# A change to a kernel

A Trainium2 kernel in raw Bass. Each change is traced through the code before it is run; then its result is given, and at the end why.

## The inputs

The reference program's inputs, by name, type and shape:

~~~text
x: float32 [8, 512, 256]
cond_256: float32 [8, 64]
cond_64: float32 [8, 64]
mask_SxS_bk1: bool [512, 512]
L0_cond_Wq: float32 [256, 256]
L0_cond_Wk: float32 [256, 256]
L0_cond_Wv: float32 [256, 256]
L0_cond_Wo: float32 [256, 256]
L0_cond_rms_scale: float32 [256]
L0_cond_Wc: float32 [512, 64]
L0_cond_bc: float32 [512]
L1_cond_rms_w: float32 [256]
L1_cond_wg_W: float32 [256, 8]
L1_cond_wg_b: float32 [8]
L1_cond_gg_W: float32 [64, 8]
L1_cond_gg_b: float32 [8]
L1_cond_W1: float32 [8, 256, 512]
L1_cond_b1: float32 [8, 512]
L1_cond_W2: float32 [8, 512, 512]
L1_cond_b2: float32 [8, 512]
L1_cond_W3: float32 [8, 512, 256]
L1_cond_b3: float32 [8, 256]
L2_cond_input_basis: float32 [64, 256]
L2_cond_mode_to_rank: float32 [64, 64]
L2_cond_output_basis: float32 [64, 256]
L3_cond_q_right: float32 [4, 64]
L3_cond_spectral_gate: float32 [1, 1, 1, 64]
~~~

## The kernel

This version passes the check below. Parts that the changes do not touch are left out, as marked.

~~~python
import numpy as np
from contextlib import ExitStack
import concourse.bass as bass
import concourse.mybir as mybir
F32 = mybir.dt.float32
F32R = mybir.dt.float32r
BF16 = mybir.dt.bfloat16
U8 = mybir.dt.uint8
I32 = mybir.dt.int32
U32 = mybir.dt.uint32
ALU = mybir.AluOpType
ACT = mybir.ActivationFunctionType
AX = mybir.AxisListType
P = 128
B, S, E = 8, 512, 256
H = 16
D = E // H
C = 64
NX = 8
M = 512
KT = E // P
ST = S // P
NT = B * ST
GH = 4
NG = H // GH
GROUPS = B * NG
# ... lines 27 to 31 left out
TW = 256
TT = TW // P
TOPK = 2
NTILES = B * S * TOPK // TW + NX - 1
# ... lines 36 to 38 left out
RW = E + 2
KB = 64
# ... lines 41 to 49 stand in the diff
        for event in events:
            n += step
            self.value[event] = n
    def at(self, event):
        return self.sem, self.value[event]
class Count:
    def __init__(self, sem, stages):
        self.sem, self.value, self.n, total = sem, {}, 0, 0
        for stage, steps in stages:
            total += steps
            self.value[stage] = total
    def at(self, stage, before=0):
        return self.sem, self.value[stage] - before
# ... lines 63 to 65 left out
    def wait_ge(self, sem, value):
        if value > self.seen.get(sem.name, 0):
            self.seen[sem.name] = value
            self.engine.wait_ge(sem, value)
def chain(b, out):
    last = b == B - 1
    out.append(("residual", b))
    for _ in range(0 if last else 6):
        yield
    out.append(("normalised", b))
    for _ in range(0 if last else 8):
# ... lines 77 to 85 left out
    for _ in range(0 if last else 4):
# ... lines 87 to 105 left out
    for _ in range(0 if last else 4):
# ... lines 107 to 158 left out
def attention_order(out, side):
# ... lines 160 to 166 left out
    def work_off():
        step = todo.pop(0)
        if step[0] == "chain":
            chains.append(chain(step[1], out))
        else:
# ... lines 172 to 177 stand in the diff
            todo += project_steps(b + 1)
# ... lines 179 to 184 left out
        for k in range(ST):
# ... lines 186 to 197 left out
            if k == 1 and 0 <= i - 3 < GROUPS:
# ... lines 199 to 204 stand in the diff
    while todo:
        work_off()
    for rest in chains:
        for n, _ in enumerate(rest):
# ... lines 209 to 266 stand in the diff
            out.append(("turn", j + 2))
    add_output(NTILES - 1, TT - 1)
# ... lines 269 to 287 left out
def _build(nc, ctx, d, out):
    V, A, G, T = nc.vector, nc.scalar, nc.gpsimd, nc.tensor
    first, second, third = [], [], []
# ... lines 291 to 306 left out
    order = first + second + third
    phase = ExitStack()
    def sb(name, shape, dt=F32):
        return phase.enter_context(nc.sbuf_tensor(name, shape, dt))
    def lasting(name, shape, dt=F32):
        return ctx.enter_context(nc.sbuf_tensor(name, shape, dt))
# ... lines 313 to 329 stand in the diff
    xw = [sb(f"xw{i}", [P, ST, RW]) for i in range(TOPK)]
    x1T = sb("x1T", [P, KT, S])
    wg = sb("wg", [P, KT, NX])
    rmsw = sb("rmsw", [P, KT])
# ... lines 334 to 341 stand in the diff
    logits = sb("logits", [P, ST + 1, NX])
# ... lines 343 to 346 left out
    tbi = sb("tbi", [P, NX], I32)
# ... lines 348 to 353 stand in the diff
    mneg = sb("mneg", [P, 2, ST, S], BF16)
    most = sb("most", [P, ST, S], BF16)
    xT = [sb(f"xT{i}", [P, KT, S]) for i in range(2)]
# ... lines 357 to 364 stand in the diff
    rowmax = [sb(f"rowmax{i}", [P, GH, ST]) for i in range(2)]
# ... lines 366 to 372 stand in the diff
    osb = sb("osb", [P, ST, E])
# ... lines 374 to 377 left out
    wc = sb("wc", [C + 1, 2 * E])
# ... lines 379 to 410 stand in the diff
    def signal(name, events, step=1):
        return Signal(sem(name), events, step)
    def of(name):
        return stages(order, name)
# ... lines 415 to 429 left out
    multiplied = [signal(f"multiplied{n}", of(f"layer{n}")) for n in (1, 2, 3)]
# ... lines 431 to 439 left out
    x1T_ready = signal("x1T_ready", of("turn_x1"))
    logits_ready = signal("logits_ready", of("gate"))
    gate_exped = signal("gate_exped", of("gate_exp"))
    ranks_ready = signal("ranks_ready", of("place"))
# ... lines 444 to 451 stand in the diff
    x2T_high = signal("x2T_high", of("turn_x2"))
# ... lines 453 to 457 left out
    normal = Count(sem("normal"), [(at, 3 + at[0] % 2) for at in of("normalise")])
    squares = Count(sem("squares"), [(s, 4 if s[0] == "residual" else 1) for s in order if s[0] in ("residual", "square_x1")])
    scaled = Count(sem("scaled"), [(at, ST) for at in of("normalised")])
    PICKS = {"gate_max": 1, "gate_norm": 2, "pick": 2, "picked": 2, "index": 1}
    gate_dve = Count(sem("gate_dve"), [(s, PICKS[s[0]]) for s in order if s[0] in PICKS])
# ... lines 463 to 465 left out
    MATRIX = {"gram": 2, "eliminate": 3, "orthogonalise": 1 + 1 + 4 * BETA + 5, "norm": 3, "root": 1 + 4 * BETA, "unit": 1,
# ... lines 467 to 475 stand in the diff
    summed = signal("summed", of("last"))
# ... lines 477 to 479 left out
    max_split = Count(sem("max_split"), [(at, 5) for at in of("split_maxima")])
# ... lines 481 to 487 stand in the diff
    dma_cond, dma_wo, dma_small, dma_pad = sem("dma_cond"), sem("dma_wo"), sem("dma_small"), sem("dma_pad")
# ... lines 489 to 492 left out
    dma_mrow = [sem(f"dma_mrow{i}") for i in range(2)]
# ... lines 494 to 509 stand in the diff
    misc_users = [s for s in first if s[0] in misc_stages]
    misc_place = {s: n for n, s in enumerate(misc_users)}
# ... lines 512 to 518 left out
    outs_place = {at: n for n, at in enumerate(of("layer3"))}
    def evicted(step):
        name, *at = step
        at = tuple(at)
# ... lines 523 to 529 stand in the diff
        return bank[6 + n % 2], n >= 2 and evicted(misc_users[n - 2])
    def turns_bank(step):
        n = turns_place[step]
        return bank[6 + n % 2], n >= 2 and evicted(turns_users[n - 2])
    def side_bank(step):
        return misc_bank(step) if step in misc_place else turns_bank(step)
    def hidden_bank(step):
        n = hidden_place[step]
# ... lines 538 to 548 stand in the diff
        return col_scored.at((b * NG + NG - 1, ST - 1, GH - 1))
    def weighed_all(gi):
        return weighed.at((gi, ST - 1))
    n_rev, n_base, n_tok, n_lost, n_tile = 0, NX, 2 * NX, 2 * NX + NT, 2 * NX + NT + 1
    rev, first_row = flts[:, n_rev:n_rev + NX], flts[:, n_base:n_base + NX]
# ... lines 554 to 566 left out
        for _ in range(BETA):
# ... lines 568 to 587 left out
    def attention_done(queue):
        queue.wait_ge(*max_found.at((LAST_GROUP, GH - 1, ST - 1)))
        queue.wait_ge(*weighed_all(LAST_GROUP))
        queue.wait_ge(*normal.at((LAST_GROUP,)))
        queue.wait_ge(*counted.at((B - 1,)))
        queue.wait_ge(*gate_pool.at(("index", B - 1, TOPK - 1)))
        queue.wait_ge(tables, N_TABLE)
        for k in range(TOPK):
            queue.wait_ge(dma_scatter[k], 16 * ST * B)
        queue.wait_ge(dma_x1, 16 * B)
# ... lines 598 to 603 stand in the diff
        def load_x(b):
            if b >= 2:
                sp.wait_ge(*v_projected.at((b - 2, ST - 1)))
            start(xT[b % 2][:, :, :], xT_dram[:, b * S:(b + 1) * S].rearrange("(k p) s -> p k s", p=P)).then_inc(dma_x[b % 2], 16)
        def load_xin(b):
            if b >= 2:
                sp.wait_ge(*rooted.at(("normalised", b - 2)))
                sp.wait_ge(*rows_second.at((b - 2,)))
# ... lines 612 to 619 left out
        for name, *at in first:
# ... lines 621 to 656 left out
            elif name == "prepare":
                sp.wait_ge(constants_made, CONSTANTS)
                start(routed[NULL_ROW:NULL_ROW + TW, :].rearrange("(t p) c -> p t c", p=P), empty[:, :, :]).then_inc(dma_pad, 16)
                start(x2_dram[B * S:, :].rearrange("(t p) c -> p t c", p=P), empty[:, :, 0:E]).then_inc(dma_pad, 16)
            elif name == "maxima_rows":
                gi, = at
                b = gi // NG
                sp.wait_ge(*max_rows.at((gi,)))
                if b >= 2:
                    sp.wait_ge(*last_col(b - 2))
# ... lines 667 to 672 stand in the diff
            elif name == "normalised":
                b, = at
                sp.wait_ge(*rooted.at(("normalised", b)))
                start(x2_dram[b * S:(b + 1) * S, :].rearrange("(j p) e -> p j e", p=P), xw[0][:, :, 0:E]).then_inc(dma_x1, 16)
                if b + 2 < B:
                    load_xin(b + 2)
        sp.wait_ge(tables, N_TABLE)
        sp.wait_ge(dma_small, 16 * N_SMALL)
# ... lines 681 to 700 stand in the diff
                if j >= NS:
                    sp.wait_ge(dma_add, 16 * TT * (j - NS + 1))
# ... lines 703 to 714 stand in the diff
                start(scratch[1][:, E:E + QD], d["gate"].unsqueeze(0).to_broadcast([P, QD])).then_inc(dma_quat, 16)
            elif name == "fetch_x2":
                b, = at
                sp.wait_ge(dma_add, 16 * TT * NTILES)
                sp.wait_ge(*matrix.at(("basis_done",)))
                if b >= NL:
                    sp.wait_ge(*summed.at((b - NL, ST - 1)))
                start(x2b[b % NL][:, :, :], x2_dram[b * S:(b + 1) * S, :].rearrange("(j p) e -> p j e", p=P)).then_inc(dma_x2[b % NL], 16)
# ... lines 723 to 728 left out
    def tensor_program(engine):
        pe = Queue(engine)
        def take(bank_and_signal):
            ps, freed = bank_and_signal
# ... lines 733 to 735 left out
        def products(ps, weights, factors):
            for k, (w, x) in enumerate(zip(weights, factors)):
                for n, (p, q) in enumerate(((0, 0), (0, 1), (1, 0))):
                    product = T.matmul(ps, w[p], x[q], start=(k == 0 and n == 0), stop=(k == len(weights) - 1 and n == 2))
            return product
# ... lines 741 to 765 left out
        for step in first:
# ... lines 767 to 883 left out
        for step in second:
            name, *at = step
            if name == "turn":
                j, = at
                ps = take(turns_bank(step))
                pe.wait_ge(dma_rows[j % NS], 16 * (j // NS + 1))
                for k in range(KT):
                    for tt in range(TT):
                        product = T.transpose(ps[:, k * TW + tt * P:k * TW + (tt + 1) * P],
                                              rows[j % NS][:, tt, k * P:(k + 1) * P], ident[:, :])
                product.then_inc(rows_turned.sem, 1)
# ... lines 895 to 925 stand in the diff
            name, *at = step
            if name == "turn_x2":
                b, k = at
                ps = take(turns_bank(step))
                pe.wait_ge(dma_x2[b % NL], 16 * (b // NL + 1))
# ... lines 931 to 941 left out
    def scalar_program(engine):
        act = Queue(engine)
        for step in first:
            name, *at = step
            if name == "project":
                b, qk, half = at
                n = project_place[b, qk, half]
                ps, _ = misc_bank(step)
# ... lines 950 to 955 left out
            elif name == "project_v":
                b, st = at
                ps, _ = misc_bank(step)
# ... lines 959 to 963 left out
            elif name == "prepare":
                act.wait_ge(dma_cond, 16 * N_COND)
                A.activation(condw[:, 1], condw[:, 0], ACT.Exp, scale=-1.0).then_inc(cond_exped.sem, 1)
            elif name == "modulation":
                b, = at
                ps, _ = misc_bank(step)
                act.wait_ge(*modulated.at((b,)))
# ... lines 971 to 976 stand in the diff
                act.wait_ge(*max_turned.at((gi,)))
                if gi >= 2:
                    act.wait_ge(dma_mrow[gi % 2], 16 * GH * (gi // 2))
                A.activation(mrow[gi % 2][:, :], ps[0:GH * PARTS, :], ACT.Copy).then_inc(max_rows.sem, 1)
# ... lines 981 to 987 left out
            elif name == "project_o":
                b, st = at
                ps, _ = misc_bank(step)
# ... lines 991 to 997 left out
            elif name == "turn_x1":
                b, k = at
                ps, _ = misc_bank(step)
# ... lines 1001 to 1004 left out
            elif name == "logits":
                b, = at
                ps, _ = misc_bank(("gate", b))
# ... lines 1008 to 1016 left out
            elif name == "ranks":
                b, = at
                ps, _ = misc_bank(("place", b))
# ... lines 1020 to 1026 left out
        for x in range(0, NX, 2):
            row = nc.scalar.value_load(table[0:1, 2 * NTILES + x:2 * NTILES + x + 1], min_val=0, max_val=NULL_ROW - TW)
            nc.scalar.dma_start(routed[bass.ds(row, TW), :].rearrange("(t p) c -> p t c", p=P), empty[:, :, :]).then_inc(pads_scalar, 16)
        attention_done(act)
        for step in second:
            name, *at = step
            if name == "turn":
# ... lines 1034 to 1061 stand in the diff
                A.activation(yout[j % 2][:, tt], yout[j % 2][:, tt], ACT.Copy,
                             scale=rows[j % NS][:, tt, E:E + 1]).then_inc(y_scaled.sem, 1)
            elif name == "mixed":
                b, = at
                ps, _ = side_bank(step)
# ... lines 1067 to 1070 left out
        for step in third:
            name, *at = step
            if name == "turn_x2":
                b, k = at
                ps, _ = turns_bank(step)
# ... lines 1076 to 1087 left out
    def vector_program(engine):
# ... lines 1089 to 1100 left out
        def side_stage(step):
# ... lines 1102 to 1105 left out
            gate, norm = scratch[1][:, E:E + QD], scratch[1][:, E + QD:E + 2 * QD]
# ... lines 1107 to 1113 left out
            if name == "gram":
                ps, _ = side_bank(step)
# ... lines 1116 to 1119 left out
            elif name == "eliminate":
                j, = at
                ps, _ = side_bank(step)
# ... lines 1123 to 1185 left out
            elif name == "combined":
                b, = at
                ps, _ = side_bank(step)
# ... lines 1189 to 1191 left out
        for step in first:
# ... lines 1193 to 1323 left out
        def v(op, *args, **kw):
            if table_n[0]:
                dve.wait_ge(tables, table_n[0])
            op(*args, **kw).then_inc(tables, 1)
            table_n[0] += 1
# ... lines 1329 to 1332 left out
        counts = run[(B - 1) % 2][:, ST, :]
# ... lines 1334 to 1338 left out
        for n, width in enumerate((1, 2, 4)):
            v(V.tensor_copy, tb[:, 2 + n, 0:width], tb[:, 1 + n, 0:width])
            v(V.tensor_tensor, tb[:, 2 + n, width:], tb[:, 1 + n, width:], tb[:, 1 + n, :NX - width], ALU.add)
        end, base = tb[:, 4], tb[:, 5]
        v(V.tensor_tensor, base, end, tb[:, 0], ALU.subtract)
        expert, left8, first_tile, chunk, used = (tv[:, n] for n in range(5))
# ... lines 1345 to 1350 left out
        v(V.tensor_tensor, chunk, tile_no, first_tile, ALU.subtract)
        v(V.tensor_scalar, used, expert, float(NX), float(TW), ALU.is_lt, ALU.mult)
# ... lines 1353 to 1393 stand in the diff
        for step in third:
# ... lines 1395 to 1404 left out
            elif name == "last":
                b, st = at
                ps, _ = hidden_bank(step)
# ... lines 1408 to 1412 left out
    def gpsimd_program(engine):
# ... lines 1414 to 1418 left out
        def constant(op, *args, **kw):
            if made[0]:
                pool.wait_ge(constants_made, made[0])
            op(*args, **kw).then_inc(constants_made, 1)
            made[0] += 1
        G.memset(ident[:, :], 0.0).then_inc(ident_made, 1)
        pool.wait_ge(ident_made, 1)
        G.affine_select(out=ident[:, :], in_=ident[:, :], compare_op=ALU.not_equal, fill=1.0, base=0, pattern=[[-1, P]],
                        channel_multiplier=1).then_inc(ident_made, 1)
        for step in first:
# ... lines 1429 to 1435 left out
            elif name == "constants":
# ... lines 1437 to 1440 left out
                constant(G.memset, condS[C:C + 1, :], 1.0)
                constant(G.iota, ints[:, n_rev:n_rev + NX], [[-1, NX]], base=NX, channel_multiplier=0)
# ... lines 1443 to 1449 stand in the diff
                constant(G.memset, ones[:, :], 1.0)
                constant(G.memset, run[1][:, ST, :], 0.0)
                constant(G.affine_select, out=upper[:, :], in_=ones[:, :], compare_op=ALU.is_gt, fill=0.0, base=0,
                         pattern=[[1, P]], channel_multiplier=-1)
                constant(G.memset, below[:, :], -1.0)
# ... lines 1455 to 1460 stand in the diff
                done = max_split.value[gi,] - 5
# ... lines 1462 to 1558 left out
                                     xw[k][:, st, :], None).then_inc(dma_scatter[k], 16)
# ... lines 1560 to 1578 stand in the diff
    block.sync(sync_program)
# ... lines 1580 to 1583 left out
def kernel(**inputs):
# ... lines 1585 to 1588 left out
    x = a["x"].reshape(B * S, E)
# ... lines 1590 to 1595 stand in the diff
        "WqT": a["L0_cond_Wq"].T, "WkT": a["L0_cond_Wk"].T, "WvT": a["L0_cond_Wv"].T, "WoT": a["L0_cond_Wo"].T,
# ... lines 1597 to 1604 stand in the diff
    }
# ... lines 1606 to 1612 left out
~~~

## The check

Each version is built for the chip and then run in the instruction-level simulator with its race detector on. The run must end, and the outputs must be finite and agree with the reference within bounds. A version can fail by a data race, a semaphore race, a deadlock, NaN or inf, wrong values, a read of memory that it has not written, or a refusal by the build. The simulator fills memory that was never written with NaN and refuses most reads of bytes that still belong to an earlier tile.

## Change 1, to the kernel above

~~~diff
--- before.py
+++ after.py
@@ -41,9 +41,14 @@
 BETA = 3
 HT = M // P
 CW = 512
-NR, NS, NL = 2, 5, 4
+NS, NL = 5, 4
 QD = E // 4
 W_COLS = ((0, KT * M), (KT * M, (KT + HT) * M), ((KT + HT) * M, (KT + HT) * M + HT * E))
+W_ALL = W_COLS[2][1]
+B_ALL = 2 * HT + E
+CHUNKS = NX * W_ALL // CW
+CHUNKS_IN_GROUP = 2
+FIRST_HALF = (NTILES + 1) // 2
 class Signal:
     def __init__(self, sem, events, step=1):
         self.sem, self.value, n = sem, {}, 0
@@ -172,6 +177,8 @@
             out.append(step)
     out.extend(project_steps(0) + value_steps(0))
     out.append(("constants",))
+    for c in range(CHUNKS_IN_GROUP):
+        out.append(("fetch_chunk", c))
     for i in range(GROUPS + 4):
         b = i // NG
         if (i == 2 or i % NG == 0 and i) and b + 1 < B:
@@ -199,6 +206,16 @@
                 out.append(("normalise", i - 3))
             if k == 2 and 0 <= i - 1 < GROUPS:
                 out.append(("maxima_rows", i - 1))
+            for c in range(CHUNKS_IN_GROUP):
+                n = (i - 2) * CHUNKS_IN_GROUP + c
+                if k == 0 and 0 <= n < CHUNKS:
+                    out.append(("split_chunk", n))
+                if k == 3 and 0 <= n < CHUNKS:
+                    out.append(("store_chunk", n))
+                    if n + CHUNKS_IN_GROUP < CHUNKS:
+                        out.append(("fetch_chunk", n + CHUNKS_IN_GROUP))
+            if k == 3 and i == GROUPS - NG // 2:
+                out.append(("first_weights",))
             for _ in range(2 if len(todo) > 12 else 1):
                 if todo:
                     work_off()
@@ -209,58 +226,51 @@
             if n % 2:
                 next(side)
 def expert_order(out, side):
-    def fetch_weights(layer, j):
+    def fetch(layer, j):
         if j < NTILES:
             out.append(("fetch_weights", layer, j))
     def fetch_rows(j):
         if j < NTILES:
             out.append(("fetch_rows", j))
-    def split(layer, j, c):
-        if j < NTILES:
-            out.append(("split", layer, j, c))
-            if (c + 1) * CW == W_COLS[layer][1] - W_COLS[layer][0]:
-                fetch_weights(layer, j + NR)
     def add_output(j, tt):
         if j >= 0:
             out.append(("add", j, tt))
             if tt == TT - 1:
                 fetch_rows(j + NS)
     fetch_rows(0)
-    for layer in (1, 2):
-        fetch_weights(layer, 0)
-    fetch_rows(1)
-    for layer in range(3):
-        fetch_weights(layer, 1)
-    for j in range(2, NS):
+    for j in range(2):
+        for layer in range(3):
+            fetch(layer, j)
+        out.append(("fetch_biases", j))
+        fetch_rows(j + 1)
+    for j in range(3, NS):
         fetch_rows(j)
     out.append(("quaternions",))
     out.append(("turn", 0))
-    split(0, 0, 0)
-    split(0, 0, 1)
     for m in range(HT):
         out.append(("layer1", 0, m))
-        split(1, 0, m)
-    for c in range(2):
-        split(2, 0, c)
-        split(0, 1, c)
+    fetch(0, 2)
     out.append(("turn", 1))
     for j in range(NTILES):
         for m in range(HT):
             out.append(("layer2", j, m))
-            split(1, j + 1, m)
             if m == 1:
                 next(side, None)
+        fetch(1, j + 2)
         add_output(j - 1, TT - 1)
         for m in range(HT):
             if j + 1 < NTILES:
                 out.append(("layer1", j + 1, m))
-            split(2 - m // 2 * 2, j + 1 + m // 2, m % 2)
             if m == 0:
                 next(side, None)
+        fetch(0, j + 3)
         for tt in range(TT):
             out.append(("layer3", j, tt))
             if tt == 0:
                 next(side, None)
+        fetch(2, j + 2)
+        if j + 2 < NTILES:
+            out.append(("fetch_biases", j + 2))
         for tt in range(TT - 1):
             add_output(j, tt)
         if j + 2 < NTILES:
@@ -313,17 +323,20 @@
     bank = [ctx.enter_context(nc.psum_tensor(f"bank{i}", [P, 512], F32)) for i in range(8)]
     ident = lasting("ident", [P, P])
     empty = lasting("empty", [P, TT, RW])
-    table = lasting("table", [P, 2 * NTILES + NX], I32)
+    table = lasting("table", [P, 3 * NTILES + NX], I32)
     mtrT = lasting("mtrT", [KB, KB])
     obm = lasting("obm", [KB, E])
     basis = lasting("basis", [KB, E])
-    quat = lasting("quat", [P, KT, E])
     cond_cols = lasting("cond_cols", [C, 2, B])
     below = lasting("below", [KB, KB])
     elim = lasting("elim", [KB, 2 * KB])
     raw = lasting("raw", [KB, 2, KB])
     pivot = lasting("pivot", [KB, 8])
-    stacks0 = [lasting(f"{n}0", [P, H, S], BF16) for n in ("qst", "kst")]
+    with nc.sbuf_tensor("stacks0", [P, 2, H, S], BF16) as stacks0:
+        pass
+    with nc.sbuf_tensor("w0_loaded", [P, 2, W_ALL], F32) as w0_loaded:
+        pass
+    w0 = lasting("w0", [P, 2, W_ALL], F32R)
     identb = sb("identb", [P, P], BF16)
     upper = sb("upper", [P, P], BF16)
     ones = sb("ones", [P, P], BF16)
@@ -334,8 +347,8 @@
     ggw = sb("ggw", [C + 2, NX])
     condR = sb("condR", [C + 2, B])
     newton = sb("newton", [P, 4, ST])
-    ints = sb("ints", [P, 2 * NX + NT + 1 + NTILES], I32)
-    flts = sb("flts", [P, 2 * NX + NT + 1 + NTILES])
+    ints = sb("ints", [P, 2 * NX + NT + 1 + 2 * FIRST_HALF], I32)
+    flts = sb("flts", [P, 2 * NX + NT + 1 + 2 * FIRST_HALF])
     gt = sb("gt", [P, 8, ST, NX])
     gs = sb("gs", [P, 8, ST])
     cnt = sb("cnt", [P, ST, NX], BF16)
@@ -348,6 +361,7 @@
     x1T_flat = x1T[:, :, :].rearrange("p k s -> p (k s)")
     tj = x1T_flat[:, 0:2 * NTILES * NX].rearrange("p (a t x) -> p a t x", a=2, x=NX)
     tv = x1T_flat[:, 2 * NTILES * NX:(2 * NX + 6) * NTILES].rearrange("p (a t) -> p a t", a=6)
+    loaded = x1T_flat[:, (2 * NX + 6) * NTILES:(2 * NX + 7) * NTILES + 2]
     wqk = sb("wqk", [P, 2, KT, E])
     wv = sb("wv", [P, KT, E])
     wo = sb("wo", [P, NG // 2, E])
@@ -357,8 +371,8 @@
     xin = [sb(f"xin{i}", [P, ST, E]) for i in range(2)]
     parts = [sb(f"parts{i}", [P, 2, PARTS, S], BF16) for i in range(2)]
     rest = [sb(f"rest{i}", [P, S]) for i in range(2)]
-    qst = [stacks0[0], sb("qst1", [P, H, S], BF16)]
-    kst = [stacks0[1], sb("kst1", [P, H, S], BF16)]
+    qst = [stacks0[:, 0], sb("qst1", [P, H, S], BF16)]
+    kst = [stacks0[:, 1], sb("kst1", [P, H, S], BF16)]
     vaug = [sb(f"vaug{i}", [P, ST, H, 32]) for i in range(2)]
     junk = [sb(f"junk{i}", [P, S], BF16) for i in range(2)]
     squared = [sb(f"squared{i}", [P, E], BF16) for i in range(2)]
@@ -366,7 +380,7 @@
     negm = [sb(f"negm{i}", [P, 2, GH, ST]) for i in range(2)]
     m3 = [sb(f"m3_{i}", [P, ST, GH, PARTS], BF16) for i in range(2)]
     mrow = [sb(f"mrow{i}", [GH * PARTS, S], BF16) for i in range(2)]
-    pt = [sb(f"pt{i}", [P, S]) for i in range(11)]
+    pt = [sb(f"pt{i}", [P, S]) for i in range(8)]
     turned = [sb(f"turned{i}", [P, 16, 32]) for i in range(2)]
     rden = [sb(f"rden{i}", [P, 16]) for i in range(2)]
     oT = [sb(f"oT{i}", [P, NG // 2, S]) for i in range(2)]
@@ -379,32 +393,32 @@
     rmsb = sb("rmsb", [P, E])
     gain = [sb(f"gain{i}", [P, E]) for i in range(2)]
     shift = [sb(f"shift{i}", [P, E]) for i in range(2)]
+    w_parts = [sb(f"w_parts{i}", [P, 2, CW], F32R) for i in range(CHUNKS_IN_GROUP)]
     phase.close()
-    stacked = [a[:, :, :].rearrange("p h s -> p (h s)").bitcast(F32) for a in stacks0]
-    raw_w = [[stacked[i][:, a:b] for i in range(NR)] for a, b in W_COLS]
-    w_hi = [sb(f"w_hi{i}", [P, W_COLS[2][1]], F32R) for i in range(2)]
-    w_lo = [sb(f"w_lo{i}", [P, W_COLS[2][1]], F32R) for i in range(2)]
-    bias = [sb(f"bias{i}", [P, 2 * HT]) for i in range(NS)]
-    bias3 = [sb(f"bias3_{i}", [P, E]) for i in range(NS)]
+    with nc.sbuf_tensor("w1_loaded", [P, 2, W_ALL], F32) as w1_loaded:
+        pass
+    w_loaded, w = [w0_loaded, w1_loaded], [w0, sb("w1", [P, 2, W_ALL], F32R)]
+    biases = [sb(f"biases{i}", [P, B_ALL]) for i in range(2)]
     rows = [sb(f"rows{i}", [P, TT, RW]) for i in range(NS)]
     full = [sb(f"full{i}", [P, TW]) for i in range(4)]
-    fullT = sb("fullT", [P, KT * TW])
     rowsT = [[sb(f"rowsT{i}_{n}", [P, KT, TW], F32R) for n in range(2)] for i in range(2)]
     hid1 = [[sb(f"hid1_{i}_{n}", [P, HT, TW], F32R) for n in range(2)] for i in range(2)]
     hid2 = [[sb(f"hid2_{i}_{n}", [P, HT, TW], F32R) for n in range(2)] for i in range(2)]
     yout = [sb(f"yout{i}", [P, TT, E]) for i in range(2)]
+    quat = sb("quat", [P, KT, E])
     ab = [sb(f"ab{i}", [P, KT, E]) for i in range(B)]
     rcob = [sb(f"rcob{i}", [KB, 2, E]) for i in range(2)]
     x2b = [sb(f"x2b{i}", [P, ST, E]) for i in range(NL)]
     ctx.enter_context(phase)
     scratch = [x2b[i // 2][:, i % 2 * 2:i % 2 * 2 + 2].rearrange("p s e -> p (s e)") for i in range(2 * NL)]
-    x2T = [raw_w[1][i][:, 0:KT * S].rearrange("p (k s) -> p k s", k=KT) for i in range(NR)]
-    fin = [raw_w[1][i][:, KT * S:].rearrange("p (s e) -> p s e", s=ST) for i in range(NR)]
-    x2T_hi, x2T_lo = ([w[i][:, 0:KT * S].rearrange("p (k s) -> p k s", k=KT) for i in range(2)] for w in (w_hi, w_lo))
-    ab_hi, ab_lo = ([w[i][:, KT * S:KT * (S + E)] for i in range(2)] for w in (w_hi, w_lo))
+    x2T_hi, x2T_lo = ([w[i][:, n, 0:KT * S].rearrange("p (k s) -> p k s", k=KT) for i in range(2)] for n in range(2))
+    ab_hi, ab_lo = ([w[i][:, n, KT * S:KT * (S + E)] for i in range(2)] for n in range(2))
+    x2T = [w_loaded[i][:, 0, 2 * KT * S:3 * KT * S].rearrange("p (k s) -> p k s", k=KT) for i in range(2)]
+    fin = [w_loaded[i][:, 1, 2 * KT * S:2 * KT * S + ST * E].rearrange("p (s e) -> p s e", s=ST) for i in range(2)]
     x_dram, xT_dram = d["x"], d["xT"]
     split_dram = nc.dram_tensor("split_parts", (B, 2, PARTS, H // 8 * P, S), BF16, kind="Internal").ap()
     x2_dram = nc.dram_tensor("x2", (B * S + TW, E), F32, kind="Internal").ap()
+    split_weights = nc.dram_tensor("split_weights", (NX, P, 2, W_ALL), F32, kind="Internal").ap()
     routed = nc.dram_tensor("routed", (LOST_ROW + P, RW), F32, kind="Internal").ap()
     def sem(name):
         return ctx.enter_context(nc.semaphore(name))
@@ -444,8 +458,8 @@
     cond_exped = signal("cond_exped", [()])
     pads_scalar = sem("pads_scalar")
     mixed_ready = signal("mixed_ready", of("mixed"))
-    full_rows = signal("full_rows", of("turn"))
-    w_high = signal("w_high", of("split"))
+    rows_high = signal("rows_high", of("turn"))
+    w_high = signal("w_high", of("split_chunk"))
     activated = signal("activated", [(n, *at) for s, *at in order for n in (1, 2) if s == f"layer{n}"])
     y_scaled = signal("y_scaled", of("layer3"))
     x2T_whole = signal("x2T_whole", of("turn_x2"))
@@ -467,9 +481,9 @@
               "gate_quat": 1, "right": 4, "left": 2, "spread": 4, "basis_copy": 1, "basis_quat": 5, "basis_done": 1,
               "ranked": 1, "combined": 1}
     matrix = Count(sem("matrix"), [(s, MATRIX[s[0]] - (s[0] == "left" and s[2] == 0)) for s in order if s[0] in MATRIX])
-    rows_split = Count(sem("rows_split"), [(at, 2) for at in of("turn")])
-    w_low = signal("w_low", of("split"))
-    hidden_high = signal("hidden_high", [(n, *at) for s, *at in order for n in (1, 2) if s == f"layer{n}"])
+    rows_split = signal("rows_split", of("turn"))
+    rectified = signal("rectified", [(n, *at) for s, *at in order for n in (1, 2) if s == f"layer{n}"])
+    hidden_low = signal("hidden_low", [(n, *at) for s, *at in order for n in (1, 2) if s == f"layer{n}"])
     y_biased = signal("y_biased", of("layer3"))
     x2T_low = signal("x2T_low", of("turn_x2"))
     ab_low = signal("ab_low", [(b,) for b in range(B)])
@@ -481,7 +495,7 @@
     rows_second = signal("rows_second", of("normalised"))
     CHOICE = {"logits": 2, "gate_max": 1, "gate_norm": 1, "pick": 3, "picked": 2, "count": 1, "ranks": 7, "slot": 1, "index": 3}
     gate_pool = Count(sem("gate_pool"), [(s, CHOICE[s[0]] - 2 * (s[0] == "picked" and s[2] > 0)) for s in order if s[0] in CHOICE])
-    hidden_low = signal("hidden_low", [(n, *at) for s, *at in order for n in (1, 2) if s == f"layer{n}"])
+    w_low = signal("w_low", of("split_chunk"))
     ROOTED = {"residual": 2 + 1 + 4 * BETA, "normalised": 1, "root_x1": 2 + 4 * BETA}
     rooted = Count(sem("rooted"), [(s, ROOTED[s[0]]) for s in order if s[0] in ROOTED])
     dma_w, dma_wv, dma_masks = sem("dma_weights"), sem("dma_value_weights"), sem("dma_masks")
@@ -494,16 +508,19 @@
     dma_x1 = sem("dma_residual")
     dma_scatter = [sem(f"dma_scatter{i}") for i in range(TOPK)]
     pads_sync = sem("pads_sync")
-    dma_w3 = [[sem(f"dma_w{n}_{i}") for i in range(NR)] for n in range(3)]
+    dma_chunk = [sem(f"dma_chunk{i}") for i in range(CHUNKS_IN_GROUP)]
+    dma_split = [sem(f"dma_split{i}") for i in range(CHUNKS_IN_GROUP)]
+    dma_layer = [[sem(f"dma_layer{n}_{i}") for i in range(2)] for n in range(3)]
+    dma_biases = [sem(f"dma_biases{i}") for i in range(2)]
     dma_rows = [sem(f"dma_rows{i}") for i in range(NS)]
-    dma_bias = [sem(f"dma_bias{i}") for i in range(NS)]
     dma_add = sem("dma_add")
     dma_quat = sem("dma_quat")
     dma_x2 = [sem(f"dma_x2_{i}") for i in range(NL)]
     dma_out = [sem(f"dma_out{i}") for i in range(2)]
     CONSTANTS = 20
+    CHANGED = 2 * NTILES + NX
     N_SMALL, N_COND, N_WO = 12, 4, 2 * GH
-    N_TABLE = 23
+    N_TABLE = 27
     PREPARED = 1 + KT + 3
     misc_stages = ("project", "project_v", "modulation", "maxima_rows", "project_o", "turn_x1", "gate", "place", "gram",
                    "eliminate")
@@ -523,7 +540,7 @@
         if name in ("gram", "eliminate", "combined"):
             return matrix.at(step, 1 if name == "gram" else 0)
         return {"project": rests, "project_v": v_ready, "modulation": gains, "maxima_rows": max_rows, "project_o": o_ready,
-                "turn_x1": x1T_ready, "gate": logits_ready, "place": ranks_ready, "mixed": mixed_ready, "turn": full_rows,
+                "turn_x1": x1T_ready, "gate": logits_ready, "place": ranks_ready, "mixed": mixed_ready, "turn": rows_split,
                 "turn_x2": x2T_whole, "last": summed}[name].at(at)
     def misc_bank(step):
         n = misc_place[step]
@@ -538,11 +555,16 @@
         if n < 4:
             return bank[n], False
         name, *at = hidden_users[n - 4]
-        freed = summed.at(tuple(at)) if name == "last" else activated.at((int(name[-1]), *at))
+        freed = summed.at(tuple(at)) if name == "last" else hidden_low.at((int(name[-1]), *at))
         return bank[n % 4], freed
-    W_SRC = ((d["W1"], M), (d["W2"], M), (d["W3"], E))
     LAST_GROUP = GROUPS - 1
-    last_split = {(layer, j): (layer, j, (W_COLS[layer][1] - W_COLS[layer][0]) // CW - 1) for layer in range(3) for j in range(NTILES)}
+    def layer_loaded(layer, j):
+        return dma_layer[layer][j % 2], 16 * (j // 2 + 1 + (j % 2 == 0))
+    def biases_loaded(j):
+        return dma_biases[j % 2], 16 * (j // 2 + 1)
+    def weights_of(j, layer, a, b):
+        first = W_COLS[layer][0]
+        return [w[j % 2][:, n, first + a:first + b] for n in range(2)]
     def last_product(layer, j):
         return multiplied[layer].at((j, (HT, HT, TT)[layer] - 1))
     def last_col(b):
@@ -598,6 +620,8 @@
         queue.wait_ge(pads_scalar, 16 * NX // 2)
         queue.wait_ge(pads_sync, 16 * NX // 2)
         queue.wait_ge(dma_pad, 32)
+        for n in range(CHUNKS_IN_GROUP):
+            queue.wait_ge(dma_split[n], 16 * CHUNKS // CHUNKS_IN_GROUP)
     def sync_program(engine):
         sp = Queue(engine)
         start = nc.sync.dma_start
@@ -667,6 +691,24 @@
                 for hh in range(GH):
                     start(qst[b % 2][KQ:KQ + PARTS, gi % NG * GH + hh, :],
                           mrow[gi % 2][hh * PARTS:(hh + 1) * PARTS, :]).then_inc(dma_mrow[gi % 2], 16)
+            elif name == "fetch_chunk":
+                c, = at
+                if c >= CHUNKS_IN_GROUP:
+                    sp.wait_ge(dma_split[c % CHUNKS_IN_GROUP], 16 * (c // CHUNKS_IN_GROUP))
+                e, a = divmod(c * CW, W_ALL)
+                start(w_parts[c % CHUNKS_IN_GROUP][:, 1].bitcast(F32), d["W"][e, :, a:a + CW]).then_inc(dma_chunk[c % CHUNKS_IN_GROUP], 16)
+            elif name == "store_chunk":
+                c, = at
+                e, a = divmod(c * CW, W_ALL)
+                sp.wait_ge(*w_low.at((c,)))
+                start(split_weights[e, :, :, a:a + CW],
+                      w_parts[c % CHUNKS_IN_GROUP][:, :, :].bitcast(F32)).then_inc(dma_split[c % CHUNKS_IN_GROUP], 16)
+            elif name == "first_weights":
+                sp.wait_ge(*last_col(B - 2))
+                for n in range(CHUNKS_IN_GROUP):
+                    sp.wait_ge(dma_split[n], 16 * W_ALL // CW // CHUNKS_IN_GROUP)
+                for layer, (a, z) in enumerate(W_COLS):
+                    start(w_loaded[0][:, :, a:z], split_weights[0, :, :, a:z]).then_inc(dma_layer[layer][0], 16)
             elif name == "residual":
                 if at[0] == 0:
                     load_xin(1)
@@ -681,20 +723,25 @@
         for x in range(1, NX, 2):
             row = nc.sync.value_load(table[0:1, 2 * NTILES + x:2 * NTILES + x + 1], min_val=0, max_val=NULL_ROW - TW)
             start(routed[bass.ds(row, TW), :].rearrange("(t p) c -> p t c", p=P), empty[:, :, :]).then_inc(pads_sync, 16)
-        def fetch_weights(layer, j):
-            src, width = W_SRC[layer]
-            if j >= NR:
-                sp.wait_ge(*w_low.at(last_split[layer, j - NR]))
-            else:
-                sp.wait_ge(*last_col(B - 2))
-            expert = nc.sync.value_load(table[0:1, NTILES + j:NTILES + j + 1], min_val=0, max_val=NX - 1)
-            start(raw_w[layer][j % NR][:, :].rearrange("p (k m) -> p k m", m=width),
-                  src[bass.ds(expert, 1)].rearrange("e (k p) m -> p (e k) m", p=P)).then_inc(dma_w3[layer][j % NR], 16)
-        fetch_weights(0, 0)
         attention_done(sp)
         for name, *at in second + third:
             if name == "fetch_weights":
-                fetch_weights(*at)
+                layer, j = at
+                if j >= 2:
+                    sp.wait_ge(*last_product(layer, j - 2))
+                elif j == 0:
+                    sp.wait_ge(dma_layer[layer][0], 16)
+                a, z = W_COLS[layer]
+                expert = nc.sync.value_load(table[0:1, NTILES + j:NTILES + j + 1], min_val=0, max_val=NX - 1)
+                other = nc.sync.value_load(table[0:1, CHANGED + j:CHANGED + j + 1], min_val=0, max_val=1)
+                start(w_loaded[j % 2][:, :, a:z], split_weights[bass.ds(expert, 1), :, :, a:z].rearrange("e p n c -> p (e n) c"),
+                      cond=other).then_inc(dma_layer[layer][j % 2], 16)
+            elif name == "fetch_biases":
+                j, = at
+                if j >= 2:
+                    sp.wait_ge(*y_scaled.at((j - 2, TT - 1)))
+                expert = nc.sync.value_load(table[0:1, NTILES + j:NTILES + j + 1], min_val=0, max_val=NX - 1)
+                start(biases[j % 2][:, :], d["biases"][bass.ds(expert, 1)].rearrange("e p c -> p (e c)")).then_inc(dma_biases[j % 2], 16)
             elif name == "fetch_rows":
                 j, = at
                 n = j % NS
@@ -703,12 +750,6 @@
                     sp.wait_ge(*y_scaled.at((j - NS, TT - 1)))
                 row = nc.sync.value_load(table[0:1, j:j + 1], min_val=0, max_val=NULL_ROW)
                 start(rows[n][:, :, :], routed[bass.ds(row, TW), :].rearrange("(t p) c -> p t c", p=P)).then_inc(dma_rows[n], 16)
-                if j >= NS:
-                    sp.wait_ge(*activated.at((2, j - NS, HT - 1)))
-                    sp.wait_ge(*y_biased.at((j - NS, TT - 1)))
-                expert = nc.sync.value_load(table[0:1, NTILES + j:NTILES + j + 1], min_val=0, max_val=NX - 1)
-                start(bias[n][:, :], d["b12"][bass.ds(expert, 1)].rearrange("e p c -> p (e c)")).then_inc(dma_bias[n], 16)
-                start(bias3[n][:, :], d["b3"][bass.ds(expert, 1)].to_broadcast([P, E])).then_inc(dma_bias[n], 16)
             elif name == "quaternions":
                 start(scratch[0], d["cond"].rearrange("b c -> (b c)").unsqueeze(0).to_broadcast([P, B * C])).then_inc(dma_quat, 16)
                 start(scratch[1][:, 0:E], d["q_right"].rearrange("b c -> (b c)").unsqueeze(0).to_broadcast([P, E])).then_inc(dma_quat, 16)
@@ -895,31 +936,27 @@
             elif name == "layer1":
                 j, m = at
                 ps = take(hidden_bank(step))
-                pe.wait_ge(*w_low.at((0, j, 1)))
+                pe.wait_ge(*layer_loaded(0, j))
                 pe.wait_ge(*rows_split.at((j,)))
-                products(ps[:, 0:TW], [[x[:, k * M + m * P:k * M + (m + 1) * P] for x in (w_hi[j % 2], w_lo[j % 2])] for k in range(KT)],
+                products(ps[:, 0:TW], [weights_of(j, 0, k * M + m * P, k * M + (m + 1) * P) for k in range(KT)],
                          [[x[:, k, :] for x in rowsT[j % 2]] for k in range(KT)]).then_inc(multiplied[0].sem, 1)
             elif name == "layer2":
                 j, m = at
-                o = W_COLS[1][0]
                 ps = take(hidden_bank(step))
-                pe.wait_ge(*w_low.at((1, j, HT - 1)))
-                for k in range(HT):
-                    pe.wait_ge(*hidden_low.at((1, j, k)))
-                products(ps[:, 0:TW], [[x[:, o + k * M + m * P:o + k * M + (m + 1) * P] for x in (w_hi[j % 2], w_lo[j % 2])] for k in range(HT)],
+                pe.wait_ge(*layer_loaded(1, j))
+                pe.wait_ge(*hidden_low.at((1, j, HT - 1)))
+                products(ps[:, 0:TW], [weights_of(j, 1, k * M + m * P, k * M + (m + 1) * P) for k in range(HT)],
                          [[x[:, k, :] for x in hid1[j % 2]] for k in range(HT)]).then_inc(multiplied[1].sem, 1)
             elif name == "layer3":
                 j, tt = at
-                o = W_COLS[2][0]
                 n = outs_place[j, tt]
                 ps = bank[4 + n % 2]
                 if n >= 2:
                     pe.wait_ge(*y_biased.at((j - 1, tt)))
-                pe.wait_ge(*w_low.at((2, j, 1)))
-                for k in range(HT):
-                    pe.wait_ge(*hidden_low.at((2, j, k)))
+                pe.wait_ge(*layer_loaded(2, j))
+                pe.wait_ge(*hidden_low.at((2, j, HT - 1)))
                 products(ps[:, 0:E], [[x[:, k, tt * P:(tt + 1) * P] for x in hid2[j % 2]] for k in range(HT)],
-                         [[x[:, o + k * E:o + (k + 1) * E] for x in (w_hi[j % 2], w_lo[j % 2])] for k in range(HT)]).then_inc(multiplied[2].sem, 1)
+                         [weights_of(j, 2, k * E, (k + 1) * E) for k in range(HT)]).then_inc(multiplied[2].sem, 1)
             else:
                 side_stage(step)
         for step in third:
@@ -971,6 +1008,11 @@
                 if b >= 2:
                     act.wait_ge(*rooted.at(("residual", b - 2)))
                 A.activation(shift[b % 2][:, :], ps[:, 0:E], ACT.Copy).then_inc(shifts.sem, 1)
+            elif name == "split_chunk":
+                c, = at
+                n = c % CHUNKS_IN_GROUP
+                act.wait_ge(dma_chunk[n], 16 * (c // CHUNKS_IN_GROUP + 1))
+                A.activation(w_parts[n][:, 0], w_parts[n][:, 1].bitcast(F32), ACT.Copy).then_inc(w_high.sem, 1)
             elif name == "maxima_rows":
                 gi, = at
                 ps, _ = misc_bank(step)
@@ -1034,28 +1076,20 @@
                 j, = at
                 ps, _ = turns_bank(step)
                 act.wait_ge(*rows_turned.at((j,)))
-                if j:
-                    act.wait_ge(*rows_split.at((j - 1,)))
-                A.activation(fullT[:, :], ps[:, :], ACT.Copy).then_inc(full_rows.sem, 1)
-            elif name == "split":
-                layer, j, c = at
-                a = W_COLS[layer][0] + c * CW
-                act.wait_ge(dma_w3[layer][j % NR], 16 * (j // NR + 1))
                 if j >= 2:
-                    act.wait_ge(*last_product(layer, j - 2))
-                A.activation(w_hi[j % 2][:, a:a + CW], raw_w[layer][j % NR][:, c * CW:(c + 1) * CW], ACT.Copy).then_inc(w_high.sem, 1)
+                    act.wait_ge(*last_product(0, j - 2))
+                A.activation(rowsT[j % 2][0][:, :, :].rearrange("p k t -> p (k t)"), ps[:, :], ACT.Copy).then_inc(rows_high.sem, 1)
             elif name in ("layer1", "layer2"):
                 n = int(name[-1])
                 j, m = at
                 ps, _ = hidden_bank(step)
-                place = activated.value[n, j, m] - 1
                 act.wait_ge(*multiplied[n - 1].at((j, m)))
-                act.wait_ge(dma_bias[j % NS], 32 * (j // NS + 1))
-                if place >= len(full):
-                    act.wait_ge(hidden_low.sem, place - len(full) + 1)
+                act.wait_ge(*biases_loaded(j))
+                if j >= 2:
+                    act.wait_ge(*last_product(n, j - 2))
                 column = (n - 1) * HT + m
-                A.activation(full[place % len(full)][:, :], ps[:, 0:TW], ACT.Relu,
-                             bias=bias[j % NS][:, column:column + 1]).then_inc(activated.sem, 1)
+                A.activation((hid1, hid2)[n - 1][j % 2][0][:, m, :], ps[:, 0:TW], ACT.Relu,
+                             bias=biases[j % 2][:, column:column + 1]).then_inc(activated.sem, 1)
             elif name == "layer3":
                 j, tt = at
                 act.wait_ge(*y_biased.at((j, tt)))
@@ -1353,41 +1387,44 @@
         v(V.tensor_tensor, chunk, chunk, used, ALU.mult)
         v(V.scalar_tensor_tensor, table[:, 0:NTILES], expert, float(REGION), chunk, ALU.mult, ALU.add)
         v(V.tensor_scalar, table[:, NTILES:2 * NTILES], expert, float(NX - 1), None, ALU.min)
-        v(V.tensor_tensor, table[:, 2 * NTILES:], first_row, counts, ALU.add)
+        v(V.memset, loaded[:, 0:1], 0.0)
+        v(V.memset, loaded[:, 1:2], -1.0)
+        v(V.tensor_scalar, loaded[:, 2:], expert, float(NX - 1), None, ALU.min)
+        v(V.tensor_tensor, table[:, CHANGED:], loaded[:, 2:], loaded[:, 0:NTILES], ALU.not_equal)
+        v(V.tensor_tensor, table[:, 2 * NTILES:CHANGED], first_row, counts, ALU.add)
         assert table_n[0] == N_TABLE, table_n
         attention_done(dve)
         for step in second:
             name, *at = step
             if name == "turn":
                 j, = at
+                ps, _ = turns_bank(step)
                 hi, lo = (rowsT[j % 2][n][:, :, :].rearrange("p k t -> p (k t)") for n in range(2))
-                dve.wait_ge(*full_rows.at((j,)))
-                if j >= 2:
-                    dve.wait_ge(*last_product(0, j - 2))
-                V.tensor_copy(hi, fullT[:, :]).then_inc(rows_split.sem, 1)
-                dve.wait_ge(*rows_split.at((j,), 1))
-                V.tensor_tensor(lo, fullT[:, :], hi.bitcast(F32), ALU.subtract).then_inc(rows_split.sem, 1)
-            elif name == "split":
-                layer, j, c = at
-                a = W_COLS[layer][0] + c * CW
-                dve.wait_ge(*w_high.at((layer, j, c)))
-                V.tensor_tensor(w_lo[j % 2][:, a:a + CW], raw_w[layer][j % NR][:, c * CW:(c + 1) * CW],
-                                w_hi[j % 2][:, a:a + CW].bitcast(F32), ALU.subtract).then_inc(w_low.sem, 1)
+                dve.wait_ge(*rows_high.at((j,)))
+                V.tensor_tensor(lo, ps[:, :], hi.bitcast(F32), ALU.subtract).then_inc(rows_split.sem, 1)
             elif name in ("layer1", "layer2"):
                 n = int(name[-1])
                 j, m = at
-                h = full[(activated.value[n, j, m] - 1) % len(full)]
+                ps, _ = hidden_bank(step)
+                hi, lo = (part[:, m, :] for part in (hid1, hid2)[n - 1][j % 2])
+                column = (n - 1) * HT + m
+                place = rectified.value[n, j, m] - 1
+                h = full[place % len(full)]
+                dve.wait_ge(*multiplied[n - 1].at((j, m)))
+                dve.wait_ge(*biases_loaded(j))
+                if place >= len(full):
+                    dve.wait_ge(hidden_low.sem, place - len(full) + 1)
+                V.tensor_scalar(h[:, :], ps[:, 0:TW], biases[j % 2][:, column:column + 1], 0.0,
+                                ALU.add, ALU.max).then_inc(rectified.sem, 1)
                 dve.wait_ge(*activated.at((n, j, m)))
-                if j >= 2:
-                    dve.wait_ge(*last_product(n, j - 2))
-                V.tensor_copy((hid1, hid2)[n - 1][j % 2][0][:, m, :], h[:, :]).then_inc(hidden_high.sem, 1)
+                dve.wait_ge(*rectified.at((n, j, m)))
+                V.tensor_tensor(lo, h[:, :], hi.bitcast(F32), ALU.subtract).then_inc(hidden_low.sem, 1)
             elif name == "layer3":
                 j, tt = at
                 dve.wait_ge(*multiplied[2].at((j, tt)))
-                dve.wait_ge(dma_bias[j % NS], 32 * (j // NS + 1))
                 if j >= 2:
                     dve.wait_ge(dma_add, 16 * TT * (j - 1))
-                V.tensor_tensor(yout[j % 2][:, tt], bank[4 + outs_place[j, tt] % 2][:, 0:E], bias3[j % NS][:, :],
+                V.tensor_tensor(yout[j % 2][:, tt], bank[4 + outs_place[j, tt] % 2][:, 0:E], biases[j % 2][:, 2 * HT:],
                                 ALU.add).then_inc(y_biased.sem, 1)
             else:
                 side_stage(step)
@@ -1443,7 +1480,7 @@
                 constant(G.iota, ints[:, n_base:n_base + NX], [[REGION, NX]], base=0, channel_multiplier=0)
                 constant(G.iota, ints[:, n_tok:n_tok + NT], [[P, NT]], base=0, channel_multiplier=1)
                 constant(G.iota, ints[:, n_lost:n_lost + 1], [[1, 1]], base=LOST_ROW, channel_multiplier=1)
-                constant(G.iota, ints[:, n_tile:n_tile + NTILES], [[1, NTILES]], base=0, channel_multiplier=0)
+                constant(G.iota, ints[:, n_tile:n_tile + 2 * FIRST_HALF], [[1, FIRST_HALF], [FIRST_HALF, 2]], base=0, channel_multiplier=0)
                 constant(G.iota, empty[:, :, E + 1].bitcast(I32), [[P, TT]], base=B * S, channel_multiplier=1)
                 constant(G.memset, empty[:, :, 0:E + 1], 0.0)
                 constant(G.memset, condR[C:C + 2, :], 1.0)
@@ -1455,6 +1492,12 @@
                 constant(G.affine_select, out=below[:, :], in_=below[:, :], compare_op=ALU.is_gt, fill=0.0, base=0,
                          pattern=[[-1, KB]], channel_multiplier=1)
                 assert made[0] == CONSTANTS, made
+            elif name == "split_chunk":
+                c, = at
+                n = c % CHUNKS_IN_GROUP
+                pool.wait_ge(*w_high.at((c,)))
+                G.tensor_tensor(w_parts[n][:, 1], w_parts[n][:, 1].bitcast(F32), w_parts[n][:, 0].bitcast(F32),
+                                ALU.subtract).then_inc(w_low.sem, 1)
             elif name == "split_maxima":
                 gi, = at
                 n, dst = negm[gi % 2], m3[gi % 2]
@@ -1560,19 +1603,11 @@
         attention_done(pool)
         for step in second:
             name, *at = step
-            if name in ("layer1", "layer2"):
-                n = int(name[-1])
-                j, m = at
-                h = full[(activated.value[n, j, m] - 1) % len(full)]
-                hi, lo = (part[:, m, :] for part in (hid1, hid2)[n - 1][j % 2])
-                pool.wait_ge(*hidden_high.at((n, j, m)))
-                G.tensor_tensor(lo, h[:, :], hi.bitcast(F32), ALU.subtract).then_inc(hidden_low.sem, 1)
-            elif name == "add":
+            if name == "add":
                 j, tt = at
-                n = j * TT + tt
                 pool.wait_ge(*y_scaled.at((j, tt)))
-                if n:
-                    pool.wait_ge(dma_add, 16 * n)
+                if j:
+                    pool.wait_ge(dma_add, 16 * TT * j)
                 G.indirect_dma_start(x2_dram, bass.IndirectOffsetOnAxis(ap=rows[j % NS][:, tt, E + 1:E + 2].bitcast(U32), axis=0),
                                      yout[j % 2][:, tt], None, compute_op=ALU.add).then_inc(dma_add, 16)
     block = ctx.enter_context(nc.Block())
@@ -1590,6 +1625,8 @@
     mask = a["mask_SxS_bk1"]
     def columns(b):
         return b.reshape(NX, M // P, P).transpose(0, 2, 1)
+    def rows_of(m):
+        return m.reshape(NX, m.shape[1] // P, P, m.shape[2]).transpose(0, 2, 1, 3).reshape(NX, P, -1)
     arrays = {
         "x": x, "xT": x.T, "mask": mask, "maskT": mask.T,
         "cond": a["cond_256"], "condT": a["cond_256"].T, "cond64T": a["cond_64"].T,
@@ -1597,8 +1634,9 @@
         "rms_scale": a["L0_cond_rms_scale"], "WcT": a["L0_cond_Wc"].T, "bc": a["L0_cond_bc"],
         "rms_w": a["L1_cond_rms_w"].reshape(KT, P).T, "wg_W": a["L1_cond_wg_W"], "wg_b": a["L1_cond_wg_b"],
         "gg_W": a["L1_cond_gg_W"], "gg_b": a["L1_cond_gg_b"],
-        "W1": a["L1_cond_W1"], "W2": a["L1_cond_W2"], "W3": a["L1_cond_W3"],
-        "b12": np.concatenate([columns(a["L1_cond_b1"]), columns(a["L1_cond_b2"])], axis=2), "b3": a["L1_cond_b3"],
+        "W": np.concatenate([rows_of(a["L1_cond_W1"]), rows_of(a["L1_cond_W2"]), rows_of(a["L1_cond_W3"])], axis=2),
+        "biases": np.concatenate([columns(a["L1_cond_b1"]), columns(a["L1_cond_b2"]),
+                                  np.broadcast_to(a["L1_cond_b3"][:, None, :], (NX, P, E))], axis=2),
         "input_basis": a["L2_cond_input_basis"], "mtr": a["L2_cond_mode_to_rank"],
         "mtrT": a["L2_cond_mode_to_rank"].T, "output_basis": a["L2_cond_output_basis"],
         "q_right": a["L3_cond_q_right"], "gate": a["L3_cond_spectral_gate"].reshape(-1),
~~~

### Trace

1. Inventory, in diff order.
 - Constants: W_ALL = 4096, B_ALL = 264, CHUNKS = 8·4096/512 = 64, FIRST_HALF = 20 (NTILES = 39).
 - Attention order gains fetch_chunk, split_chunk, store_chunk, first_weights. Expert order loses split and gains fetch and fetch_biases.
 - Buffers: table widened, quat moved to the second phase, stacks0/w0_loaded/w0 share one place, n_tile has 40 columns, `loaded` lies in x1T, pt goes from 11 to 8, w_parts is new, w1 and biases replace raw_w, w_hi, w_lo, bias, bias3, and x2T, fin, ab move.
 - DRAM gains split_weights.
 - Semaphores: rows_high, rectified, dma_chunk, dma_split, dma_layer, dma_biases; hidden_low moves to VectorE and w_low to GpSimd; N_TABLE = 27.
 - Programs: sync fetches, PE waits, ScalarE writing rowsT and hid high parts from PSUM, VectorE reading PSUM in turn and layers, four table operations, the iota, GpSimd split_chunk, and looser add waits. Host arrays are repacked.

2. Chunk order. n = (i−2)·2 + c: i=2 gives 0 and 1, i=17 gives 30 and 31, i=33 gives 62 and 63; the loop reaches i=35. Fetches 0 and 1 precede it, and each store c queues fetch c+2 while c+2 < 64. Every chunk is fetched, split and stored once.

3. May fetch c+2 overwrite bytes in use? It waits `sp.wait_ge(dma_split[c % CHUNKS_IN_GROUP], 16 * (c // CHUNKS_IN_GROUP))`; for c=2 that is 16, chunk 0's completed store. The store waited for w_low, GpSimd waited for w_high, and ScalarE waited for dma_chunk. Each parity has one fetch and one store in flight, so no increment can be mistaken for another. GpSimd's in-place subtraction touches SBUF only.

4. first_weights at i=30, k=3. It waits for `last_col(B - 2)`, group 27, the last user of the even stacks. It also waits dma_split ≥ 64 on each parity: four chunks each, which is expert 0's eight. Later stores touch other experts. stacks0 is 2·16·512·2 = 32768 bytes and w0 is 2·4096·4 = 32768, so the three names cover one range. The weights are written under w_loaded and read under w, bytes equal.

5. Table. Four operations are new, so 23+4 = 27. `loaded` is columns 858 to 898 of 1024, 41 wide: 0, −1, then 39 experts. Position j compares with expert j−2; j=0 compares with preloaded expert 0, and j=1 always differs. CHANGED = 86, leaving 39 of 125 columns. The iota gives 0,20,1,21,…,18,38,19 in its first 39, every tile once. The lines deriving `expert` from the tile number are left out.

6. Weight loads. Even slots receive 16 from first_weights, then 16 per tile: j=0 wants 32, j=2 wants 48; odd j=1 wants 16, j=3 wants 32. j=0 first waits for the preload's 16, and j≥2 waits last_product(layer, j−2), so one load is in flight per semaphore. These values assume that a skipped `cond=other` transfer still increments. The Trainium skill does not say; this remains an open risk.

7. Sync order. fetch(1,j+2) follows layer2 j, fetch(0,j+3) follows layer1 j+1, fetch(2,j+2) follows layer3 j. Each wait names an earlier step. fetch_biases(j+2) waits y_scaled(j,1); that follows y_biased, on a VectorE queue that already waited for both activated and rectified. No cycle appears, and the biases are free by then.

8. turn. ScalarE copies the bank into rowsT high; VectorE reads `ps[:, :]` only after `dve.wait_ge(*rows_high.at((j,)))`. The bank is freed by rows_split, later than both reads. rowsT is protected by last_product(0, j−2).

9. layer1 and layer2. For j=0, m=0, layer1, PE writes a bank and increments multiplied[0]. ScalarE waits `act.wait_ge(*multiplied[n - 1].at((j, m)))` and reads `ps[:, 0:TW]` through Relu. VectorE waits `dve.wait_ge(*multiplied[n - 1].at((j, m)))`, then biases_loaded, and reads the same `ps[:, 0:TW]` in `V.tensor_scalar(h[:, :], ps[:, 0:TW], ...)`. Is there an order between these two reads? `dve.wait_ge(*activated.at((n, j, m)))` stands after the tensor_scalar, not before. ScalarE waits for last_product(n, j−2), which says nothing of VectorE. Nothing orders them.

10. Does a read beside a read matter? Both cover all 128 partitions and the same 256 columns of one 2 KiB bank, so all four quadrants coincide. The Trainium skill's PSUM page states that two different engines on one bank and quadrant collide, reads against reads included, and that ScalarE-read with VectorE-read raised the error in every execute measured. The old code let VectorE read `full` in SBUF after activated, so this unordered pair is new. It recurs for each of 39 tiles, both layers, four m, both engines released by one increment.

11. Reuse after the reads: the bank is freed by hidden_low, after VectorE waited for activated. hid is guarded by last_product(n, j−2), and full by hidden_low at place−3. PE waits for hidden_low(n, j, 3). Apart from step 9 the chain holds.

12. Adds. tt=0 and tt=1 of a tile may now overlap. A tile holds one expert, so token rows are distinct; padding rows carry B·S + 128t + p, distinct too. Waits use multiples of 32, needing both increments. A detector treating the whole x2 tensor as one destination would object, which the printed code cannot settle.

13. Third phase and space. x2T uses columns 2048–3071 of part 0, fin the same of part 1, x2T_hi/lo 0–1023, ab 1024–1535: disjoint. fetch_x2 waits for every add. quat's writers are left out. First phase changes by 8192+156−2048−6144+8 = +164 bytes; the total cannot be formed. The second phase shrinks.

14. Weighing. The dominant fault is the unordered ScalarE and VectorE read of one PSUM bank in layer1, met at the first tile. The doubt is whether the detector counts two reads as a bank conflict. The conditional load and overlapping adds rank below it. The forecast is a PSUM bank conflict.

Verdict before the run: it fails with a data race (chance of passing: 44 in 100).

### Result

The version read memory that it had not written, or went out of bounds.

~~~text
RuntimeError: Attempt to read data for sbuf tensor w0 (id: 19) accessed memory that's potentially conflicting with
  - w0_loaded (line 337, 
~~~

## Trying a fix

The message, cut after "line 337, ", refuses a read through w0 of bytes held by w0_loaded. The change opens and closes w0_loaded, then places w0 on the same range. "first_weights" and "fetch_weights" fill `w_loaded[...]`, so the writer's name is w0_loaded; layer1 for tile 0 hands PE `weights_of`, which slices `w`, so the reader's name is w0. Equal bytes do not suffice: the simulator treats these as two tensors, and no write under w0 comes between. The pair w1_loaded and w1 repeats the slip for odd tiles. Loading and reading must share one tensor. Bitcasting that tensor for the DMAs supplies this, keeps them free of a dtype cast, and leaves addresses unchanged. Separately, step 9's unordered PSUM reads need VectorE's wait on `activated` moved before its read.

~~~diff
--- before.py
+++ after.py
@@ -335,6 +335,4 @@
     with nc.sbuf_tensor("stacks0", [P, 2, H, S], BF16) as stacks0:
         pass
-    with nc.sbuf_tensor("w0_loaded", [P, 2, W_ALL], F32) as w0_loaded:
-        pass
     w0 = lasting("w0", [P, 2, W_ALL], F32R)
     identb = sb("identb", [P, P], BF16)
@@ -396,7 +394,6 @@
     w_parts = [sb(f"w_parts{i}", [P, 2, CW], F32R) for i in range(CHUNKS_IN_GROUP)]
     phase.close()
-    with nc.sbuf_tensor("w1_loaded", [P, 2, W_ALL], F32) as w1_loaded:
-        pass
-    w_loaded, w = [w0_loaded, w1_loaded], [w0, sb("w1", [P, 2, W_ALL], F32R)]
+    w = [w0, sb("w1", [P, 2, W_ALL], F32R)]
+    w_loaded = [part[:, :, :].bitcast(F32) for part in w]
     biases = [sb(f"biases{i}", [P, B_ALL]) for i in range(2)]
     rows = [sb(f"rows{i}", [P, TT, RW]) for i in range(NS)]
@@ -1415,7 +1412,7 @@
                 if place >= len(full):
                     dve.wait_ge(hidden_low.sem, place - len(full) + 1)
+                dve.wait_ge(*activated.at((n, j, m)))
                 V.tensor_scalar(h[:, :], ps[:, 0:TW], biases[j % 2][:, column:column + 1], 0.0,
                                 ALU.add, ALU.max).then_inc(rectified.sem, 1)
-                dve.wait_ge(*activated.at((n, j, m)))
                 dve.wait_ge(*rectified.at((n, j, m)))
                 V.tensor_tensor(lo, h[:, :], hi.bitcast(F32), ALU.subtract).then_inc(hidden_low.sem, 1)
~~~

Each load and its matmul now name one tensor, w0 or w1, so the refusal goes; places and totals stay. The moved wait cannot close a cycle, since `activated` never waits for `rectified`. The main risk is that the build wants the producer of an F32R matmul operand to write F32R and objects to the bitcast DMA. Skipped `cond=other` loads and the overlapping adds, hidden until now, may also show. The first risk weighs most. Chance of passing: 57 in 100.

The patched version was refused by the build.

~~~text
DOES NOT COMPILE: [INTERNAL_ERROR] [NCC_INLA001] Unhandled exception with message: === BIR verification failed ===
Reason: Instruction output is consumed by FP32r matmult I-20355 but is not rounded to FP32r
Instruction: I-8437
Opcode: Activation
Instruction Source: (Activation: I-8437)Source Kernel "kernel:"File "kernel.py",line 1116
Output index: 0
Argument AP:
Access Pattern: [[8192,128],[1,512]]
Offset: 2048
Memory Location: {w0}@SB<0,23296>(128x32768)#Internal DebugInfo: <w0||[128, 2, 4096]>
[cut]
~~~

### A second try, on top of the first

The first fault was rightly found, but the patch fell short: bitcast views of w0 and w1 also carried x2T and fin. The build names an Activation output at offset 2048 of w0, 512 wide, in rows of 8192. That offset is `2 * KT * S` = 2·2·512 and the width is S, so it is x2T[0] with k = 0, written as F32 by likely a left-out turn_x2 line. Layer2 reads columns 1024 to 3071 of w0 as F32R matmul operands, and the verifier objects although the writes come later. fin, on part 1 of the same columns, repeats the slip, as do both in w1. Rounding x2T would spoil the split into high and low parts. Both need F32 tensors of their own; the loads keep the bitcast, since the shown message objects to none.

~~~diff
--- before.py
+++ after.py
@@ -411,6 +411,6 @@
     x2T_hi, x2T_lo = ([w[i][:, n, 0:KT * S].rearrange("p (k s) -> p k s", k=KT) for i in range(2)] for n in range(2))
     ab_hi, ab_lo = ([w[i][:, n, KT * S:KT * (S + E)] for i in range(2)] for n in range(2))
-    x2T = [w_loaded[i][:, 0, 2 * KT * S:3 * KT * S].rearrange("p (k s) -> p k s", k=KT) for i in range(2)]
-    fin = [w_loaded[i][:, 1, 2 * KT * S:2 * KT * S + ST * E].rearrange("p (s e) -> p s e", s=ST) for i in range(2)]
+    x2T = [sb(f"x2T{i}", [P, KT, S])[:, :, :] for i in range(2)]
+    fin = [sb(f"fin{i}", [P, ST, E])[:, :, :] for i in range(2)]
     x_dram, xT_dram = d["x"], d["xT"]
     split_dram = nc.dram_tensor("split_parts", (B, 2, PARTS, H // 8 * P, S), BF16, kind="Internal").ap()
~~~

No F32 compute result lands in w0 or w1 any more. The four buffers add 16384 bytes per partition. w0 spans 23296 to 56064 and the printed second phase adds 133264, so with the four buffers it ends near address 205712, under 224 KiB = 229376. Their bytes are first used after attention_done. The remaining risks are a verifier complaint about the bitcast loads, the skipped conditional loads and the overlapping adds. Chance of passing: 70 in 100.

The patched version passed the check.

The pass confirms one tensor per weight slot and separate F32 tensors for `x2T` and `fin`; the patched version was not run on a chip. The patch removes both refusals, for 16384 more bytes per partition; neither was a fault in the order of the accesses or in the values. The line that writes `x2T` is left out, so its part in the second refusal rests on the offset and width in the build's message. The moved wait gives up the overlap of the two PSUM reads, and no run tested it alone. The first forecast's "`activated` never waits for `rectified`" holds only directly: through `multiplied`, PE's bank wait and `hidden_low`, it waits for earlier `rectified` events.

## Why change 1 failed

The deciding rule comes from the check's statement and the first message: bytes belong to the tensor that last wrote them, and most reads under another name are refused, a matmul's operand here among them. A shared address does not make two handles one tensor.

The build's message gives the second rule: an instruction output that the build takes as consumed by an F32R matmul must be rounded to F32R; here that is an Activation's result in the part of `w0` from which `layer2` reads its operand. The build goes by the tensor here: change 1 wrote `x2T` on the same bytes under `w0_loaded`, and it got past the build to the simulator. The order of the steps did not excuse the write, and the F32 views used by the weight loads were accepted in the passing run.

For the first fault only the checker objects: the bytes are the same and `pe.wait_ge(*layer_loaded(0, j))` stands before the read. The second refusal is likewise the build's alone: `fetch_x2` waits for every add, so the F32 results of the third phase come after the last weight read. Before the change the stacks were reused through a `.bitcast(F32)` view of the same tensors. `x2T` and `fin` lay in those views, while the matmuls read the separate F32R tensors `w_hi` and `w_lo`.

The trace in hindsight. Step 4 went wrong: "The weights are written under w_loaded and read under w, bytes equal." It saw the two names and closed on equal size, assuming that overlap of bytes was enough. The check's statement refuses "most reads of bytes that still belong to an earlier tile".

Step 13's columns are disjoint within the third phase, as it says. It did not set them against the second phase, where `layer2` reads the columns of `x2T` and `fin` as F32R weights. Once loads and reads shared a tensor, the build objected to that.

Step 14 ranked the ScalarE/VectorE read pair first, though the matmul that feeds both reads comes earlier and is refused on any schedule. The pair in steps 9 and 10 is real in the printed order. Whether the detector reports it is not run, but the PSUM page measures such read pairs as collisions on trn2. The patched version lacks it: `dve.wait_ge(*activated.at((n, j, m)))` now stands before `V.tensor_scalar`.

To carry over. When a change lays one SBUF tensor over another to change its dtype, check that each read uses the tensor through which the bytes were written, or a bitcast view of it. Equal addresses and sizes do not satisfy this simulator. Then check that no engine writes unrounded F32 results, through a view of the same tensor, where an F32R matmul reads, even in a later phase.
